# A change to a kernel

A Trainium2 kernel in Tile for eight cores. Each change is traced through the code before it is run; then its result is given, and at the end why.

## The inputs

From the reference program:

~~~python
kernel_name = 'mk_seq_preln_d1_jaxref_r8_53ecdb'
~~~

The reference program's inputs, by name, type and shape, before any split over the cores:

~~~text
L0_attn_input_states: bfloat16 [2, 512, 512]
L0_attn_in_proj_w: bfloat16 [18560, 512]
L0_attn_conv_w: bfloat16 [10240, 1, 4]
L0_attn_conv_b: bfloat16 [10240]
L0_attn_dt_bias: bfloat16 [128]
L0_attn_A_log: bfloat16 [128]
L0_attn_D: bfloat16 [128]
L0_attn_norm_w: bfloat16 [8192]
L0_attn_out_w: bfloat16 [512, 8192]
L0_ffn_w1: bfloat16 [1376, 512]
L0_ffn_w3: bfloat16 [1376, 512]
L0_ffn_w2: bfloat16 [512, 1376]
L0_ffn_lora_A1: bfloat16 [16, 512]
L0_ffn_lora_B1: bfloat16 [1376, 16]
L0_ffn_lora_A3: bfloat16 [16, 512]
L0_ffn_lora_B3: bfloat16 [1376, 16]
L0_ffn_lora_A2: bfloat16 [16, 1376]
L0_ffn_lora_B2: bfloat16 [512, 16]
~~~

## The kernel

This version passes the check below.

~~~python
import concourse.bass as bass
from concourse import mybir
from concourse.masks import make_identity
AF = mybir.ActivationFunctionType
ALU = mybir.AluOpType
BF = mybir.dt.bfloat16
F32 = mybir.dt.float32
GROUP = [list(range(8))]
ALL = ("core_a", "core_b", "hbm")
EPS = 1e-5
def input_shard_spec():
    return {
        "L0_attn_dt_bias": (ALL,),
        "L0_attn_A_log": (ALL,),
        "L0_attn_D": (ALL,),
        "L0_attn_norm_w": (ALL,),
        "L0_attn_out_w": (None, ALL),
    }
def kernel(tc, ins, outs):
    nc = tc.nc
    ins = {k: v[:] for k, v in ins.items()}
    V, S, G, PE, SY = nc.vector, nc.scalar, nc.gpsimd, nc.tensor, nc.sync
    x = ins["L0_attn_input_states"]
    w_in = ins["L0_attn_in_proj_w"]
    conv_w = ins["L0_attn_conv_w"]
    conv_b = ins["L0_attn_conv_b"]
    out = outs[0]
    pid = SY.partition_id()
    pidg = G.partition_id()
    with (
        tc.sbuf_pool(name="const", bufs=1) as cp,
        tc.sbuf_pool(name="work", bufs=2) as wp,
        tc.psum_pool(name="psum", bufs=1) as pp,
    ):
        def one(name):
            return pp.tile([128, 512], F32, tag="one", bufs=4, name=name)
        def big(name):
            return pp.tile([128, 1024], F32, tag="big", bufs=2, name=name)
        x_sb = cp.tile([128, 8, 512], BF, name="x_sb", tag="xp")
        xr = x.rearrange("b (a p) f -> p (b a) f", p=128)
        S.dma_start(out=x_sb[:, 0, :], in_=xr[:, 0, :])
        S.dma_start(out=x_sb[:, 1, :], in_=xr[:, 1, :])
        S.dma_start(out=x_sb[:, 2:4, :], in_=xr[:, 2:4, :])
        S.preload_act_table_set("natural_log_exp_and_others")
        wdtT = cp.tile([128, 4, 16], BF, name="wdtT")
        wbcT = cp.tile([128, 4, 256], BF, name="wbcT", tag="wbc")
        wxT = cp.tile([128, 4, 1024], BF, name="wxT", tag="wx")
        wgT = cp.tile([128, 4, 1024], BF, name="wgT", tag="wg")
        wdn = cp.tile([16, 512], BF, name="wdn")
        owT = cp.tile([128, 8, 512], BF, name="owT")
        cw = cp.tile([128, 10, 4], BF, name="cw")
        alog = cp.tile([128, 16], BF, name="alog")
        dtb = cp.tile([128, 16], BF, name="dtb")
        dsk = cp.tile([128, 16], BF, name="dsk")
        cbb = cp.tile([128, 10], BF, name="cbb")
        nw = cp.tile([128, 8], BF, name="nw")
        def load_x(q):
            SY.dma_start(out=x_sb[:, 2 * q:2 * q + 2, :], in_=xr[:, 2 * q:2 * q + 2, :])
        def load_wx(q):
            SY.dma_start_transpose(out=wxT[:, :, 512 * q:512 * q + 512],
                                   in_=w_in[bass.ds(8192 + pid * 1024 + 512 * q, 512), :])
        load_wx(0)
        load_x(2)
        load_x(3)
        load_wx(1)
        ident = cp.tile([128, 128], BF, name="ident")
        make_identity(nc, ident[:])
        ones = cp.tile([128, 128], BF, name="ones")
        V.memset(ones[:], 1.0)
        mhalf = cp.tile([128, 8], F32, name="mhalf")
        V.memset(mhalf[:], -0.5)
        epsc = cp.tile([128, 1], F32, name="epsc")
        V.memset(epsc[:], EPS)
        tri = cp.tile([128, 128], BF, name="tri")
        G.affine_select(out=tri[:], in_=ones[:], compare_op=ALU.is_ge, fill=0.0, base=0,
                        pattern=[[1, 128]], channel_multiplier=-1)
        tgt = cp.tile([128, 128], BF, name="tgt")
        G.affine_select(out=tgt[:], in_=ones[:], compare_op=ALU.is_gt, fill=0.0, base=0,
                        pattern=[[-1, 128]], channel_multiplier=1)
        G.dma_start(out=wdn[:], in_=w_in[bass.ds(18432 + pidg * 16, 16), :])
        for hh in range(2):
            G.dma_start(out=cw[:, 8 + hh, :], in_=conv_w[bass.ds(8192 + 1024 * hh + pidg * 128, 128), 0, :])
        G.dma_start(out=cw[:, 0:8, :],
                    in_=conv_w[bass.ds(pidg * 1024, 1024), 0, :].rearrange("(j p) k -> p j k", p=128))
        G.dma_start(out=dtb[:], in_=ins["L0_attn_dt_bias"].unsqueeze(0).to_broadcast([128, 16]))
        G.dma_start(out=alog[:], in_=ins["L0_attn_A_log"].unsqueeze(0).to_broadcast([128, 16]))
        for q in range(2):
            SY.dma_start_transpose(out=wbcT[:, :, 128 * q:128 * q + 128],
                                   in_=w_in[bass.ds(16384 + 1024 * q + pid * 128, 128), :])
        SY.dma_start(out=cbb[:, 0:8], in_=conv_b[bass.ds(pid * 1024, 1024)].rearrange("(j p) -> p j", p=128))
        for hh in range(2):
            SY.dma_start(out=cbb[:, 8 + hh:9 + hh], in_=conv_b[bass.ds(8192 + 1024 * hh + pid * 128, 128)].unsqueeze(1))
        SY.dma_start(out=nw[:], in_=ins["L0_attn_norm_w"].rearrange("(j p) -> p j", p=128))
        SY.dma_start(out=dsk[:], in_=ins["L0_attn_D"].unsqueeze(0).to_broadcast([128, 16]))
        SY.dma_start_transpose(out=wgT[:], in_=w_in[bass.ds(pid * 1024, 1024), :])
        SY.dma_start_transpose(out=owT[:], in_=ins["L0_attn_out_w"])
        w1T = cp.tile([128, 4, 1376], BF, name="w1T")
        w3T = cp.tile([128, 4, 1376], BF, name="w3T")
        aT = cp.tile([128, 4, 64], BF, name="aT")
        a2T = cp.tile([128, 11, 16], BF, name="a2T")
        bnat = cp.tile([128, 11, 64], BF, name="bnat")
        b2nat = cp.tile([128, 4, 16], BF, name="b2nat")
        SEG = [[0, 1, 2, 3, 4], [5, 6, 7]]
        xown = [cp.tile([16 * len(sg), 512], BF, name=f"xown{z}") for z, sg in enumerate(SEG)]
        sel = cp.tile([128, 5, 80], BF, name="sel")
        def load_ffn_a():
            SY.dma_start_transpose(out=w1T[:], in_=ins["L0_ffn_w1"])
            SY.dma_start_transpose(out=w3T[:], in_=ins["L0_ffn_w3"])
            SY.dma_start_transpose(out=aT[:, :, 0:16], in_=ins["L0_ffn_lora_A1"])
            SY.dma_start_transpose(out=aT[:, :, 32:48], in_=ins["L0_ffn_lora_A3"])
            SY.dma_start_transpose(out=a2T[:, 0:10, :], in_=ins["L0_ffn_lora_A2"][:, 0:1280])
            SY.dma_start_transpose(out=a2T[:, 10:11, :], in_=ins["L0_ffn_lora_A2"][:, 1248:1376])
        def load_ffn_b():
            w2T = cp.tile([128, 11, 512], BF, name="w2T", tag="w2")
            SY.dma_start_transpose(out=w2T[:, 0:10, :], in_=ins["L0_ffn_w2"][:, 0:1280])
            SY.dma_start_transpose(out=w2T[:, 10:11, :], in_=ins["L0_ffn_w2"][:, 1248:1376])
            for c0, nm in ((0, "L0_ffn_lora_B1"), (32, "L0_ffn_lora_B3")):
                SY.dma_start(out=bnat[:, 0:10, c0:c0 + 16], in_=ins[nm][0:1280, :].rearrange("(t p) r -> p t r", p=128))
                SY.dma_start(out=bnat[:, 10, c0:c0 + 16], in_=ins[nm][1248:1376, :])
            SY.dma_start(out=b2nat[:], in_=ins["L0_ffn_lora_B2"].rearrange("(t p) r -> p t r", p=128))
            for z, sg in enumerate(SEG):
                for e, i in enumerate(sg):
                    b, c = divmod(i, 4)
                    SY.dma_start(out=xown[z][16 * e:16 * e + 16, :], in_=x[b, bass.ds(128 * c + pid * 16, 16), :])
            return w2T
        rx = cp.tile([128, 3, 2048], BF, name="rx", tag="w2")
        zero = cp.tile([128, 512], BF, name="zero")
        V.memset(zero[:], 0.0)
        rx2 = cp.tile([128, 2048], BF, name="rx2", tag="part0")
        trix = rx[:, 0, :].rearrange("p (t h) -> p t h", h=16)
        diag = cp.tile([128, 16, 128], BF, name="diag")
        V.memset(aT[:], 0.0)
        V.memset(bnat[:], 0.0)
        cwf = cp.tile([128, 40], F32, name="cwf")
        cbf = cp.tile([128, 10], F32, name="cbf")
        nwf = cp.tile([128, 8], F32, name="nwf")
        xnT = cp.tile([128, 4, 1024], BF, name="xnT", tag="xnT")
        mv = cp.tile([128, 8, 2], F32, name="mv")
        rs = cp.tile([128, 8], F32, name="rs")
        lst = {}
        def ln_st(i):
            lst[i] = wp.tile([128, 6], F32, name="st", bufs=4)
            V.bn_stats(out=lst[i][:], in_=x_sb[:, i, :])
        def ln_ag(q):
            for i in (2 * q, 2 * q + 1):
                V.bn_aggr(out=mv[:, i, :], in_=lst[i][:])
        def ln_rs(q):
            sl = slice(2 * q, 2 * q + 2)
            S.activation(rs[:, sl], mv[:, sl, 1], AF.Ln, bias=epsc[:, 0:1])
            S.activation(rs[:, sl], rs[:, sl], AF.Exp, scale=-0.5)
        def ln_norm(q):
            xn = wp.tile([128, 2, 512], BF, name="xn", tag="xdt")
            for z, i in enumerate((2 * q, 2 * q + 1)):
                V.tensor_scalar(xn[:, z, :], x_sb[:, i, :], mv[:, i, 0:1], rs[:, i:i + 1], ALU.subtract, ALU.mult)
            lst["xn", q] = xn
        def ln_tp(q):
            xn = lst["xn", q]
            for z, i in enumerate((2 * q, 2 * q + 1)):
                pt = pp.tile([128, 2048], BF, tag="big", bufs=2, name="ptx")
                for k in range(4):
                    PE.transpose(pt[:, 128 * k:128 * k + 128], xn[:, z, 128 * k:128 * k + 128], ident[:])
                lst["pt", i] = pt
        def ln_cp(i, cp_):
            cp_(xnT[:, :, 128 * i:128 * i + 128], lst["pt", i][:, 0:512].rearrange("p (k t) -> p k t", k=4))
        E_ = mybir.EngineType
        region = tc.manual_schedule(engines={E_.PE, E_.DVE, E_.Activation, E_.Pool})
        region.__enter__()
        pre = [cp.tile([128, 10, 516], BF, name=f"pre{b}", tag=f"pre{b}") for b in range(2)]
        for b in range(2):
            V.memset(pre[b][:, :, 0:3], 0.0)
        G.tensor_copy(cwf[:], cw[:].rearrange("p j k -> p (j k)"))
        for j in range(32, 40):
            G.tensor_scalar(diag[:, j - 24, :], ident[:], cwf[:, j:j + 1], None, ALU.mult)
        G.tensor_copy(cbf[:], cbb[:])
        G.tensor_copy(nwf[:], nw[:])
        pw = one("pwarm")
        for i in range(12):
            PE.matmul(pw[:], ones[:], zero[:], start=True, stop=True)
        ln_st(0)
        ln_st(1)
        ln_ag(0)
        ln_rs(0)
        ln_st(2)
        ln_norm(0)
        ln_tp(0)
        ln_cp(0, S.copy)
        ln_st(3)
        ln_ag(1)
        ln_cp(1, V.tensor_copy)
        ln_rs(1)
        ln_norm(1)
        ptd = pp.tile([128, 1024], BF, tag="one", bufs=4, name="ptd")
        for k in range(4):
            PE.transpose(ptd[:, 16 * k:16 * k + 16], wdn[:, 128 * k:128 * k + 128], ident[0:16, 0:16])
        S.copy(wdtT[:].rearrange("p k h -> p (k h)"), ptd[:, 0:64])
        def proj(b, j, act=False):
            ps = one("pproj")
            for k in range(4):
                lhsT = wxT[:, k, 128 * j:128 * j + 128] if j < 8 else wbcT[:, k, 128 * (j - 8):128 * (j - 7)]
                PE.matmul(ps[:], lhsT, xnT[:, k, 512 * b:512 * b + 512], start=(k == 0), stop=(k == 3))
            if act:
                S.copy(pre[b][:, j, 3:515], ps[:])
            else:
                V.tensor_copy(pre[b][:, j, 3:515], ps[:])
        pp4 = {}
        def proj_half(j, h):
            if h == 0:
                pp4[j] = one("pproj")
            for k in range(4):
                PE.matmul(pp4[j][:, 256 * h:256 * h + 256], wxT[:, k, 128 * j:128 * j + 128],
                          xnT[:, k, 256 * h:256 * h + 256], start=(h == 0 and k == 0), stop=(k == 3),
                          skip_group_check=True)
            if h == 1:
                (S.copy if j else V.tensor_copy)(pre[0][:, j, 3:515], pp4[j][:])
        proj_half(0, 0)
        proj_half(1, 0)
        ln_tp(1)
        ln_cp(2, V.tensor_copy)
        ln_cp(3, S.copy)
        proj_half(2, 0)
        ln_st(4)
        ln_st(5)
        ln_ag(2)
        ln_rs(2)
        proj_half(3, 0)
        ln_st(6)
        ln_st(7)
        ln_ag(3)
        ln_rs(3)
        ln_norm(2)
        ln_norm(3)
        for j in range(4):
            proj_half(j, 1)
        ln_tp(2)
        ln_cp(4, S.copy)
        ln_cp(5, S.copy)
        ln_tp(3)
        ln_cp(6, V.tensor_copy)
        ln_cp(7, S.copy)
        pdt = one("pdt")
        proj(0, 4, True)
        V.tensor_copy(trix, tri[:].unsqueeze(2).to_broadcast([128, 128, 16]))
        for i in range(8):
            for k in range(4):
                PE.matmul(pdt[:, 16 * i:16 * i + 16], xnT[:, k, 128 * i:128 * i + 128], wdtT[:, k, :],
                          start=(k == 0), stop=(k == 3))
        v = cp.tile([128, 8, 16], F32, name="v")
        na = cp.tile([128, 8, 16], F32, name="na")
        dt = cp.tile([128, 8, 16], F32, name="dt")
        dtbf = cp.tile([128, 8, 16], BF, name="dtbf")
        aexp = cp.tile([128, 16], F32, name="aexp")
        dA = cp.tile([128, 8, 16], F32, name="dA")
        dAh = cp.tile([128, 8, 16], BF, name="dAh")
        dAl = cp.tile([128, 8, 16], BF, name="dAl")
        S.activation(aexp[:], alog[:], AF.Exp)
        V.tensor_tensor(v[:], pdt[:, 0:128].rearrange("p (c h) -> p c h", c=8),
                        dtb[:].unsqueeze(1).to_broadcast([128, 8, 16]), ALU.add)
        V.scalar_tensor_tensor(na[:], v[:], -1.0, v[:], ALU.mult, ALU.min)
        S.activation(na[:], na[:], AF.Exp)
        S.activation(na[:], na[:], AF.Ln, bias=1.0)
        V.scalar_tensor_tensor(dt[:], v[:], 0.0, na[:], ALU.max, ALU.add)
        V.scalar_tensor_tensor(dA[:], dt[:], -1.0, aexp[:].unsqueeze(1).to_broadcast([128, 8, 16]),
                               ALU.mult, ALU.mult)
        V.tensor_copy(dAh[:], dA[:])
        dec = cp.tile([128, 3, 128], F32, name="dec")
        ecum = dec[:, 0, :].rearrange("p (c h) -> p c h", c=8)
        wst = cp.tile([128, 8, 16], BF, name="wst")
        cdec = cp.tile([128, 8, 16], BF, name="cdec")
        def decays():
            pcu = one("pcu")
            for m, lt in enumerate((tri, tgt, ones)):
                for z, d in enumerate((dAh, dAl)):
                    PE.matmul(pcu[:, 128 * m:128 * m + 128], lt[:], d[:].rearrange("p c h -> p (c h)"),
                              start=(z == 0), stop=(z == 1))
            S.activation(dec[:].rearrange("p m f -> p (m f)"), pcu[:, 0:384], AF.Exp)
        def decays2():
            V.tensor_tensor(wst[:], dec[:, 1, :].rearrange("p (c h) -> p c h", c=8), dt[:], ALU.mult)
            V.tensor_copy(cdec[:], dec[:, 2, :].rearrange("p (c h) -> p c h", c=8))
        L = cp.tile([128, 8, 16, 128], BF, name="L")
        Rs = {}
        def mk_R(c):
            R = (rx2[:] if c % 3 == 2 else rx[:, 1 + c % 3, :]).rearrange("p (t h) -> p t h", h=16)
            eng = G if c in (4, 7) else V
            eng.tensor_tensor(R, trix, dAh[:, c, :].unsqueeze(1).to_broadcast([128, 128, 16]), ALU.mult)
            Rs[c] = R
        def diff(c, hf):
            R = Rs[c]
            pd = big("pd")
            for q in (2 * hf, 2 * hf + 1):
                PE.matmul(pd[:, 512 * (q % 2):512 * (q % 2) + 512], tgt[:],
                          R[:, 32 * q:32 * q + 32, :].rearrange("p t h -> p (t h)"), start=True, stop=True)
            S.activation(L[:, c, :, 64 * hf:64 * hf + 64].rearrange("p h t -> p t h"),
                         pd[:].rearrange("p (t h) -> p t h", h=16), AF.Exp)
        bT = cp.tile([64, 11, 128], BF, name="bT")
        b2T = cp.tile([16, 512], BF, name="b2T")
        st_ = {}
        tc_ = {}
        def conv_ta(b, j, pool=False, dve=False):
            if j == 0:
                tc_[b] = cp.tile([128, 8, 512], BF, name=f"ct{b}", tag=("xp", "wx")[b])
            t1 = wp.tile([128, 512], BF, name="t1", bufs=3)
            if pool:
                G.tensor_scalar(t1[:], pre[b][:, j, 1:513], cwf[:, 4 * j + 1:4 * j + 2], None, ALU.mult)
            else:
                S.activation(t1[:], pre[b][:, j, 1:513], AF.Copy, scale=cwf[:, 4 * j + 1:4 * j + 2])
            if dve:
                V.tensor_scalar(tc_[b][:, j, :], pre[b][:, j, 0:512], cwf[:, 4 * j:4 * j + 1], cbf[:, j:j + 1],
                                ALU.mult, ALU.add)
            else:
                S.activation(tc_[b][:, j, :], pre[b][:, j, 0:512], AF.Identity, scale=cwf[:, 4 * j:4 * j + 1],
                             bias=cbf[:, j:j + 1])
            tc_["p"].append((b, j, t1))
        def conv_tb():
            for b, j, t1 in tc_["p"]:
                V.tensor_tensor(tc_[b][:, j, :], tc_[b][:, j, :], t1[:], ALU.add)
            tc_["p"] = []
        def conv_pa(j):
            t1 = wp.tile([128, 512], BF, name="t1", bufs=3)
            G.tensor_scalar(t1[:], pre[0][:, j, 1:513], cwf[:, 4 * j + 1:4 * j + 2], None, ALU.mult)
            tc_["t1", j] = t1
        def conv_da(j):
            if j == 0:
                tc_[0] = cp.tile([128, 8, 512], BF, name="ct0", tag="xp")
            ct = tc_[0][:, j, :]
            V.tensor_scalar(ct, pre[0][:, j, 0:512], cwf[:, 4 * j:4 * j + 1], cbf[:, j:j + 1], ALU.mult, ALU.add)
            V.scalar_tensor_tensor(ct, pre[0][:, j, 2:514], cwf[:, 4 * j + 2:4 * j + 3], ct, ALU.mult, ALU.add)
            V.tensor_tensor(ct, ct, tc_["t1", j][:], ALU.add)
        tc_["p"] = []
        def conv_ua(j):
            if j == 0:
                tc_["u"] = cp.tile([128, 8, 384], BF, name="ct2", tag="pre0")
            S.activation(tc_["u"][:, j, :], pre[1][:, j, 130:514], AF.Copy, scale=cwf[:, 4 * j + 2:4 * j + 3])
        def conv_ub(j):
            ct = tc_[1][:, j, 128:512]
            V.tensor_tensor(ct, ct, tc_["u"][:, j, :], ALU.add)
        def conv_bc_pe(b):
            for m in range(2):
                ps = one("pbc")
                for k in range(4):
                    PE.matmul(ps[:], diag[:, 8 + 4 * m + k, :], pre[b][:, 8 + m, k:k + 512],
                              start=(k == 0), stop=(k == 3))
                st_["pbc", b, m] = ps
        def conv_bc_act(b):
            for m, nm in ((0, "BT"), (1, "CT")):
                t = cp.tile([128, 512], BF, name=f"{nm}{b}")
                S.activation(t[:], st_["pbc", b, m][:], AF.Silu, bias=cbf[:, 8 + m:9 + m])
                st_[nm, b] = t
        def bc2(b):
            bn = cp.tile([128, 4, 128], BF, name=f"Bn{b}")
            gm = cp.tile([128, 4, 128], BF, name=f"gm{b}")
            BT, CT = st_["BT", b], st_["CT", b]
            pt = pp.tile([128, 1024], BF, tag="one", bufs=4, name="ptb")
            for c in range(4):
                PE.transpose(pt[:, 128 * c:128 * c + 128], BT[:, 128 * c:128 * c + 128], ident[:])
            V.tensor_copy(bn[:].rearrange("p c n -> p (c n)"), pt[:, 0:512])
            pG = one("pG")
            for c in range(4):
                tsl = slice(128 * c, 128 * c + 128)
                PE.matmul(pG[:, tsl], BT[:, tsl], CT[:, tsl], start=True, stop=True)
            V.tensor_tensor(gm[:], pG[:].rearrange("p (c t) -> p c t", c=4),
                            tri[:].unsqueeze(1).to_broadcast([128, 4, 128]), ALU.mult)
            st_["Bn", b], st_["gm", b] = bn, gm
        def conv_x_pe(i):
            b, c = divmod(i, 4)
            for hf in range(2):
                ps = one("pcv")
                for jj in range(4):
                    j = 4 * hf + jj
                    o = ps[:, 128 * jj:128 * jj + 128]
                    PE.matmul(o, tc_[b][:, j, 128 * c:128 * c + 128], ident[:], start=(jj == 0), stop=False,
                              skip_group_check=True)
                    PE.matmul(o, pre[b][:, j, 128 * c + 3:128 * c + 131], diag[:, j, :],
                              start=False, stop=True, skip_group_check=True)
                st_["pcv", i, hf] = ps
        def conv_x_act(i):
            xt = wp.tile([128, 64, 16], BF, name="xt", bufs=2)
            for hf in range(2):
                S.activation(xt[:, :, 8 * hf:8 * hf + 8].rearrange("p q h -> p h q"),
                             st_["pcv", i, hf][:].rearrange("p (h q) -> p h q", h=8), AF.Silu)
            st_["xt", i] = xt
        def conv_x(i):
            conv_x_pe(i)
            conv_x_act(i)
        def gate(i, hf):
            if hf == 0:
                st_["sg", i] = wp.tile([128, 1024], BF, name="sg", bufs=3)
            sg = st_["sg", i]
            ps = one("pg")
            for k in range(4):
                PE.matmul(ps[:], xnT[:, k, 128 * i:128 * i + 128], wgT[:, k, 512 * hf:512 * hf + 512],
                          start=(k == 0), stop=(k == 3))
            S.activation(sg[:, 512 * hf:512 * hf + 512], ps[:], AF.Silu)
        def hb(ap):
            return ap.unsqueeze(1).to_broadcast([128, 64, 16])
        def h3(ap):
            return ap.rearrange("p (h q) -> p h q", h=16)
        def mk_M(i):
            b, c = divmod(i, 4)
            V.tensor_tensor(L[:, i], L[:, i], st_["gm", b][:, c, :].unsqueeze(1).to_broadcast([128, 16, 128]),
                            ALU.mult)
        def mk_xdt(i):
            xdt = wp.tile([128, 64, 16], BF, name="xdt")
            V.tensor_tensor(xdt[:], st_["xt", i][:], hb(dtbf[:, i, :]), ALU.mult)
            st_["xdt", i] = xdt
        def mk_xw(i, eng):
            if i % 4 < 3:
                xw = wp.tile([128, 64, 16], BF, name="xw")
                eng.tensor_tensor(xw[:], st_["xt", i][:], hb(wst[:, i, :]), ALU.mult)
                st_["xw", i] = xw
        def mk_xd(i):
            xd = wp.tile([128, 16, 64], BF, name="xd")
            G.tensor_tensor(xd[:], st_["xt", i][:].rearrange("p q h -> p h q"),
                            dsk[:].unsqueeze(2).to_broadcast([128, 16, 64]), ALU.mult)
            st_["xd", i] = xd
        def mk_sd(i):
            b, c = divmod(i, 4)
            if 0 < c < 3:
                st_["sn", i] = wp.tile([128, 1024], BF, name="sn")
                G.tensor_tensor(h3(st_["sn", i][:]), h3(st_["S", b][:]),
                                cdec[:, i, :].unsqueeze(2).to_broadcast([128, 16, 64]), ALU.mult)
        def inter(i):
            b, c = divmod(i, 4)
            if c == 0:
                return
            pi = big("pi")
            for hf in range(2):
                PE.matmul(pi[:, 512 * hf:512 * hf + 512], st_["CT", b][:, 128 * c:128 * c + 128],
                          st_["S", b][:, 512 * hf:512 * hf + 512], start=True, stop=True)
            z = wp.tile([128, 1024], BF, name="z", bufs=1)
            V.tensor_tensor(h3(z[:]), h3(pi[:]), ecum[:, i, :].unsqueeze(2).to_broadcast([128, 16, 64]), ALU.mult)
            st_["z", i] = z
        def intra(i):
            py = big("py")
            M, xdt = L[:, i], st_["xdt", i]
            for h in range(16):
                PE.matmul(py[:, 64 * h:64 * h + 64], M[:, h, :], xdt[:, :, h], start=True, stop=True)
            st_["py", i] = py[:]
        def comb_y(i, mid=None):
            xd = st_["xd", i][:].rearrange("p h q -> p (h q)")
            y = L[:, i, 0:8, :].rearrange("p h t -> p (h t)")
            V.tensor_tensor(y, st_["py", i], st_["z", i][:] if i % 4 else xd, ALU.add)
            if i % 4 and mid:
                mid()
            if i % 4:
                V.tensor_tensor(y, y, xd, ALU.add)
        def comb_g(i):
            y = L[:, i, 0:8, :].rearrange("p h t -> p (h t)")
            V.tensor_tensor(y, y, st_["sg", i][:], ALU.mult)
            st_["g", i] = y
        def state_pe(i):
            b, c = divmod(i, 4)
            if c == 3:
                return
            st_["pst", i] = []
            for hf in range(2):
                ps = one("pst")
                PE.matmul(ps[:], st_["Bn", b][:, c, :],
                          st_["xw", i][:, :, 8 * hf:8 * hf + 8].rearrange("p q h -> p h q"),
                          start=True, stop=True)
                st_["pst", i].append(ps)
        def state_add(i):
            b, c = divmod(i, 4)
            if c == 3:
                return
            sn = st_["sn", i] if c > 0 else wp.tile([128, 1024], BF, name="sn")
            for hf in range(2):
                hs = slice(512 * hf, 512 * hf + 512)
                if c > 0:
                    V.tensor_tensor(sn[:, hs], st_["pst", i][hf][:], sn[:, hs], ALU.add)
                else:
                    S.copy(sn[:, hs], st_["pst", i][hf][:])
            st_["S", b] = sn
        def tr_g(i):
            g = st_["g", i]
            gT = L[:, i, 8:16, :].rearrange("p h t -> p (h t)")
            st_["gT", i] = gT
            if i in (1, 2):
                SY.dma_start_transpose(out=L[:, i, 8:16, :], in_=g)
                return
            pt = pp.tile([128, 1024], BF, tag="one", bufs=4, name="ptg")
            for j in range(8):
                PE.transpose(pt[:, 128 * j:128 * j + 128], g[:, 128 * j:128 * j + 128], ident[:])
            S.copy(gT, pt[:])
        def ssq(i):
            ss = wp.tile([128, 2], F32, name="ss")
            S.activation(st_["sg", i][:], st_["g", i], AF.Square, accum_out=ss[:, 0:1])
            st_["ss", i] = ss
        def rstd(i):
            ss = st_["ss", i]
            G.tensor_scalar(ss[:, 1:2], ss[:, 0:1], 1.0 / 1024, EPS, ALU.mult, ALU.add)
            G.tensor_tensor(ss[:, 1:2], ss[:, 1:2], mhalf[:, 0:1], ALU.pow)
        def outproj(i):
            b, c = divmod(i, 4)
            gT, ss = st_["gT", i], st_["ss", i]
            if i == 4:
                part[1] = cp.tile([128, 4, 512], BF, name="part1", tag="xp")
            halves = ((0, 256), (256, 512)) if i == 7 else ((0, 512),)
            for n0, n1 in halves:
                po = one("po")
                for j in range(8):
                    PE.matmul(po[:, 0:n1 - n0], gT[:, 128 * j:128 * j + 128], owT[:, j, n0:n1],
                              start=(j == 0), stop=(j == 7))
                if n0:
                    V.tensor_scalar(part[b][:, c, n0:n1], po[:, 0:n1 - n0], ss[:, 1:2], None, ALU.mult)
                else:
                    S.activation(part[b][:, c, n0:n1], po[:, 0:n1 - n0], AF.Copy, scale=ss[:, 1:2])
        part = [cp.tile([128, 4, 512], BF, name="part0", tag="part0"), None]
        every = {}
        mine = [cp.tile([16 * len(sg), 512], BF, name=f"mine{z}", tag=f"mine{z}") for z, sg in enumerate(SEG)]
        def exchange(c0, n):
            if c0 == 0:
                st_["recv"] = cp.tile([128, 8, 512], BF, name="recv", tag="pre0")
            dst, b = st_["recv"][:, c0:c0 + n, :], c0 // 4
            with tc.collective(replica_groups=GROUP, shared_outs=[dst], sems=1) as cc:
                (rsem,) = cc.sems
                inc = cc.remote_dma_broadcast_einops(dst, part[b][:, c0 % 4:c0 % 4 + n, :], remote_sem=rsem,
                                                     rearrange="R (S a) c f -> S (R a) c f", sizes={"S": 8})
                cc.wait_inc(rsem, inc, acquire=[dst])
        def lora_prep():
            pt = pp.tile([128, 1024], BF, tag="one", bufs=4, name="ptl")
            for t in range(8):
                PE.transpose(pt[0:64, 128 * t:128 * t + 128], bnat[:, t, :], ident[:])
            V.tensor_copy(bT[:, 0:8, :].rearrange("p t f -> p (t f)"), pt[0:64, :])
            pt = pp.tile([128, 1024], BF, tag="one", bufs=4, name="ptl")
            for t in range(3):
                PE.transpose(pt[0:64, 128 * t:128 * t + 128], bnat[:, 8 + t, :], ident[:])
            for t in range(4):
                PE.transpose(pt[0:16, 384 + 128 * t:512 + 128 * t], b2nat[:, t, :], ident[:])
            V.tensor_copy(bT[:, 8:11, :].rearrange("p t f -> p (t f)"), pt[0:64, 0:384])
            V.tensor_scalar(b2T[:], pt[0:16, 384:896], 2.0, None, ALU.mult)
        def mk_sel():
            G.memset(a2T[0:32, 10, :], 0.0)
            G.memset(w2T[0:32, 10, :], 0.0)
            G.memset(sel[:], 0.0)
            G.tensor_copy(sel[:, 0, 0:16], ident[:, 0:16])
            for r in range(1, 8):
                G.tensor_tensor(sel[:, 0, 0:16], sel[:, 0, 0:16], ident[:, 16 * r:16 * r + 16], ALU.add)
            for c in range(1, 5):
                G.tensor_copy(sel[:, c, 16 * c:16 * c + 16], sel[:, 0, 0:16])
        def ffn_a1(z):
            n = len(SEG[z])
            N = 16 * n
            ps = one("pr")
            PE.matmul(ps[0:N, :], ident[0:N, 0:N], xown[z][:], start=True, stop=False)
            for c in range(n):
                PE.matmul(ps[0:N, :], sel[:, c, 0:N], st_["recv"][:, SEG[z][c], :], start=False, stop=(c == n - 1))
            x1 = wp.tile([N, 512], F32, name="x1")
            st = wp.tile([N, 6], F32, name="st2")
            m2 = wp.tile([N, 4], F32, name="m2")
            V.bn_stats(out=st[:], in_=ps[0:N, :])
            V.bn_aggr(out=m2[:, 0:2], in_=st[:])
            V.tensor_scalar(m2[:, 2:3], m2[:, 1:2], EPS, None, ALU.add)
            G.tensor_tensor(m2[:, 3:4], m2[:, 2:3], mhalf[0:N, 0:1], ALU.pow)
            S.copy(x1[:], ps[0:N, :])
            st_["x1", z], st_["lnp", z] = x1, (ps, m2)
        def ffn_r1(e):
            if e < 0:
                st_["pr1"] = [big("pra"), big("prb")]
            for h, p in enumerate(st_["pr1"]):
                hs = slice(256 * h, 256 * h + 256)
                if e < 0:
                    PE.matmul(p[0:48, 0:256], ident[0:48, 0:48], xown[1][:, hs], start=True, stop=False,
                              skip_group_check=True)
                else:
                    PE.matmul(p[0:48, 0:256], sel[:, e, 0:48], st_["recv"][:, 5 + e, hs], start=False,
                              stop=(e == 2), skip_group_check=True)
        def ffn_n1():
            st = wp.tile([48, 2, 6], F32, name="st2b", bufs=1)
            m2 = wp.tile([48, 4], F32, name="m2")
            for h, p in enumerate(st_["pr1"]):
                V.bn_stats(out=st[:, h, :], in_=p[0:48, 0:256])
            V.bn_aggr(out=m2[:, 0:2], in_=st[:])
            V.tensor_scalar(m2[:, 2:3], m2[:, 1:2], EPS, None, ALU.add)
            G.tensor_tensor(m2[:, 3:4], m2[:, 2:3], mhalf[0:48, 0:1], ALU.pow)
            nm = wp.tile([48, 1], F32, name="nmean", bufs=1)
            xc = wp.tile([48, 512], BF, name="xn2")
            S.activation(nm[:], m2[:, 0:1], AF.Copy, scale=-1.0)
            S.activation(xc[:, 256:512], st_["pr1"][1][0:48, 0:256], AF.Identity, bias=nm[:, 0:1])
            V.tensor_scalar(xc[:, 0:256], st_["pr1"][0][0:48, 0:256], m2[:, 0:1], None, ALU.subtract)
            dg = wp.tile([48, 48], BF, name="dgrs", bufs=1)
            V.tensor_scalar(dg[:], ident[0:48, 0:48], m2[:, 3:4], None, ALU.mult)
            st_["xc"], st_["dg"] = xc, dg
        def ffn_t1():
            pt = pp.tile([128, 1024], BF, tag="one", bufs=4, name="pt2")
            for k in range(4):
                PE.transpose(pt[:, 48 * k:48 * k + 48], st_["xc"][:, 128 * k:128 * k + 128], ident[0:48, 0:48])
            pb = one("prs")
            PE.matmul(pb[:, 0:48], ones[0:48, :], st_["dg"][:], start=True, stop=True)
            rb = wp.tile([128, 48], F32, name="rsb", bufs=1)
            S.copy(rb[:], pb[:, 0:48])
            xT = wp.tile([128, 4, 48], BF, name="xT21", bufs=1)
            st_["xT", 1] = xT
            V.tensor_tensor(xT[:], pt[:, 0:192].rearrange("p (k t) -> p k t", k=4),
                            rb[:].unsqueeze(1).to_broadcast([128, 4, 48]), ALU.mult)
        def ffn_a1n(z):
            N = 16 * len(SEG[z])
            ps, m2 = st_["lnp", z]
            xn = wp.tile([N, 512], BF, name="xn2")
            if z == 0:
                G.tensor_scalar(m2[:, 2:3], m2[:, 0:1], m2[:, 3:4], -1.0, ALU.mult, ALU.mult)
                S.activation(xn[:], ps[0:N, :], AF.Identity, scale=m2[:, 3:4], bias=m2[:, 2:3])
            else:
                V.tensor_scalar(xn[:], ps[0:N, :], m2[:, 0:1], m2[:, 3:4], ALU.subtract, ALU.mult)
            st_["xn2", z] = xn
        def ffn_a2(z):
            N = 16 * len(SEG[z])
            xn = st_["xn2", z]
            pt = pp.tile([128, 1024], BF, tag="one", bufs=4, name="pt2")
            for k in range(4):
                PE.transpose(pt[:, N * k:N * k + N], xn[:, 128 * k:128 * k + 128], ident[0:N, 0:N])
            xT = wp.tile([128, 4, N], BF, name=f"xT2{z}", bufs=1)
            st_["xT", z] = xT
            V.tensor_copy(xT[:].rearrange("p k t -> p (k t)"), pt[:, 0:4 * N])
        def ffn_low(z):
            N = 16 * len(SEG[z])
            xT = st_["xT", z]
            pl = one("pl")
            for k in range(4):
                PE.matmul(pl[0:64, 0:N], aT[:, k, :], xT[:, k, :], start=(k == 0), stop=(k == 3))
            low = wp.tile([64, N], BF, name="low")
            if z == 0:
                S.activation(low[:], pl[0:64, 0:N], AF.Copy, scale=2.0)
            else:
                V.tensor_scalar(low[:], pl[0:64, 0:N], 2.0, None, ALU.mult)
            st_["low", z] = low
            st_["gT2", z] = wp.tile([128, 11, N], BF, name=f"gT2{z}", bufs=1)
        def ffn_h(z, g0, g1, mid=None):
            N = 16 * len(SEG[z])
            xT, low, gT = st_["xT", z], st_["low", z], st_["gT2", z]
            n = g1 - g0
            ph = {}
            sl = wp.tile([128, 512], BF, name="sl", bufs=1)
            for nm, wT, r0 in (("h1", w1T, 0), ("h3", w3T, 32)):
                ph[nm] = one("p" + nm)
                for t in range(g0, g1):
                    f0 = 128 * t if t < 10 else 1248
                    o = ph[nm][:, N * (t - g0):N * (t - g0) + N]
                    for k in range(4):
                        PE.matmul(o, wT[:, k, f0:f0 + 128], xT[:, k, :], start=(k == 0 and t == g0), stop=False,
                                  skip_group_check=True)
                for t in range(g0, g1):
                    o = ph[nm][:, N * (t - g0):N * (t - g0) + N]
                    PE.matmul(o, bT[r0:r0 + 16, t, :], low[r0:r0 + 16, :], start=False, stop=True,
                              skip_group_check=True)
                if nm == "h1":
                    S.activation(sl[:, 0:n * N], ph["h1"][:, 0:n * N], AF.Silu)
                    if mid:
                        mid()
            V.tensor_tensor(gT[:, g0:g1, :].rearrange("p t f -> p (t f)"), ph["h3"][:, 0:n * N],
                            sl[:, 0:n * N], ALU.mult)
        def ffn_hh(z, nm, *ms):
            N = 16 * len(SEG[z])
            xT, low, gT = st_["xT", z], st_["low", z], st_["gT2", z]
            wT, r0 = (w1T, 0) if nm == "h1" else (w3T, 32)
            for m in ms:
                g0, g1 = ((0, 6), (6, 11))[m]
                ph = one("p" + nm)
                for t in range(g0, g1):
                    f0 = 128 * t if t < 10 else 1248
                    o = ph[:, N * (t - g0):N * (t - g0) + N]
                    for k in range(4):
                        PE.matmul(o, wT[:, k, f0:f0 + 128], xT[:, k, :], start=(k == 0 and t == g0), stop=False,
                                  skip_group_check=True)
                for t in range(g0, g1):
                    o = ph[:, N * (t - g0):N * (t - g0) + N]
                    PE.matmul(o, bT[r0:r0 + 16, t, :], low[r0:r0 + 16, :], start=False, stop=True,
                              skip_group_check=True)
                p = ph[:, 0:N * (g1 - g0)]
                if nm == "h1":
                    sl = wp.tile([128, 512], BF, name=f"sl{m}", tag="sg", bufs=3)
                    S.activation(sl[:, 0:N * (g1 - g0)], p, AF.Silu)
                    st_["sl", m] = sl
                else:
                    V.tensor_tensor(gT[:, g0:g1, :].rearrange("p t f -> p (t f)"), p,
                                    st_["sl", m][:, 0:N * (g1 - g0)], ALU.mult)
        def ffn_w2(z, g0, g1):
            N = 16 * len(SEG[z])
            gT = st_["gT2", z]
            if g0 == 0:
                if z == 0:
                    p = one("p2")
                    st_["pb", z] = [p[:, N * k:N * k + N] for k in range(4)]
                else:
                    p0, p1 = one("p2a"), one("p2b")
                    st_["pb", z] = [p[:, N * k:N * k + N] for p in (p0, p1) for k in range(2)]
                    st_["pbh"] = [p0, p1]
                st_["pbt", z] = p if z == 0 else None
            for t in range(g0, g1):
                for k in range(4):
                    PE.matmul(st_["pb", z][k], w2T[:, t, 128 * k:128 * k + 128], gT[:, t, :],
                              start=(t == 0 and k in ((0,) if z == 0 else (0, 2))), stop=False, skip_group_check=True)
        def ffn_w2l(z):
            N = 16 * len(SEG[z])
            pl = one("pl2")
            for t in range(11):
                PE.matmul(pl[0:16, 0:N], a2T[:, t, :], st_["gT2", z][:, t, :], start=(t == 0), stop=(t == 10))
            low2 = wp.tile([16, N], BF, name="low2")
            (V.tensor_copy if z == 1 else S.copy)(low2[:], pl[0:16, 0:N])
            st_["low2", z] = low2
        def out_l(z):
            for k in range(4):
                PE.matmul(st_["pb", z][k], b2T[:, 128 * k:128 * k + 128], st_["low2", z][:], start=False, stop=True,
                          skip_group_check=True)
        def out_y(z):
            N = 16 * len(SEG[z])
            yT = wp.tile([128, 4 * N], BF, name="yT", tag="xw")
            if z == 0:
                S.copy(yT[:], st_["pbt", 0][:, 0:4 * N])
            else:
                S.copy(yT[:, 0:2 * N], st_["pbh"][0][:, 0:2 * N])
                V.tensor_copy(yT[:, 2 * N:4 * N], st_["pbh"][1][:, 0:2 * N])
            st_["yT", z] = yT
        def out_t(z):
            N = 16 * len(SEG[z])
            yT = st_["yT", z]
            if z == 1:
                for k in range(4):
                    PE.matmul(st_["pr1"][k // 2][0:N, 128 * (k % 2):128 * (k % 2) + 128], yT[:, N * k:N * k + N],
                              ident[:], start=False, stop=True, skip_group_check=True)
                return
            pt = pp.tile([128, 1024], BF, tag="one", bufs=4, name="pto")
            for k in range(4):
                PE.transpose(pt[0:N, 128 * k:128 * k + 128], yT[:, N * k:N * k + N], ident[:])
            st_["pto", z] = pt
        def out_m(z):
            N = 16 * len(SEG[z])
            if z == 0:
                V.tensor_tensor(mine[z][:], st_["pto", z][0:N, 0:512], st_["x1", z][:], ALU.add)
            else:
                S.copy(mine[z][:, 0:256], st_["pr1"][0][0:N, 0:256])
                V.tensor_copy(mine[z][:, 256:512], st_["pr1"][1][0:N, 0:256])
        def gather(z, parts):
            every[z] = cp.tile([16 * len(SEG[z]), 8, 512], BF, name=f"every{z}", tag=("wg", "wx")[z])
            ev = [every[z][16 * e:16 * (e + n), :, :] for e, n in parts]
            with tc.collective(replica_groups=GROUP, shared_outs=ev, sems=len(parts)) as cc:
                inc = [cc.remote_dma_broadcast_einops(o, mine[z][16 * e:16 * (e + n), :], remote_sem=sm,
                                                      repeat="R p f -> S p R f")
                       for o, (e, n), sm in zip(ev, parts, cc.sems)]
                for o, sm, n in zip(ev, cc.sems, inc):
                    cc.wait_inc(sm, n, acquire=[o])
            for e, i in enumerate(SEG[z]):
                b, c = divmod(i, 4)
                (S if i == 6 else SY).dma_start(out=out[b, 128 * c:128 * c + 128, :].rearrange("(r a) f -> a r f", r=8),
                             in_=every[z][16 * e:16 * e + 16, :, :])
        mk_R(0)
        proj(0, 5, True)
        proj(0, 6, True)
        proj(0, 7)
        for j in range(3):
            conv_pa(j)
        for j in range(8):
            G.tensor_scalar(diag[:, j, :], ident[:], cwf[:, 4 * j + 3:4 * j + 4], None, ALU.mult)
        V.tensor_tensor(dAl[:], dA[:], dAh[:], ALU.subtract)
        mk_R(1)
        order = [(0, j) for j in (8, 9)] + [(1, j) for j in range(10)]
        for c in range(8):
            for hf in range(2):
                diff(c, hf)
                if order and (hf == 0 or c % 2 == 0):
                    b, j = order.pop(0)
                    proj(b, j, act=(j % 2 == 1))
            if c + 3 < 8:
                mk_R(c + 3)
            if c == 0:
                decays()
                mk_R(2)
                V.tensor_copy(dtbf[:], dt[:])
            if c == 1:
                decays2()
            conv_da(c)
            if 1 <= c <= 5:
                conv_pa(c + 2)
        u4 = cp.tile([128, 8, 128], BF, name="u4", tag="wbc")
        G.tensor_tensor(u4[:], pre[1][:, 0:8, 2:130], cw[:, 0:8, 2:3].to_broadcast([128, 8, 128]), ALU.mult)
        conv_bc_pe(0)
        load_ffn_a()
        w2T = load_ffn_b()
        def scale_ow(j0, j1):
            for j in range(j0, j1):
                V.tensor_scalar(owT[:, j, :], owT[:, j, :], nwf[:, j:j + 1], None, ALU.mult)
        def scale_ow_act(j0, j1):
            for j in range(j0, j1):
                S.activation(owT[:, j, :], owT[:, j, :], AF.Copy, scale=nwf[:, j:j + 1])
        scale_ow(0, 4)
        conv_x_pe(0)
        conv_bc_act(0)
        conv_x_act(0)
        scale_ow_act(4, 6)
        bc2(0)
        gate(0, 0)
        mk_M(0)
        mk_xdt(0)
        mk_xw(0, V)
        mk_M(1)
        conv_ta(1, 0, True, True)
        mk_xd(0)
        conv_ta(1, 1, True, True)
        gate(0, 1)
        for i in range(7):
            if i == 0:
                conv_x(1)
                mk_xw(1, G)
            inter(i)
            intra(i)
            if i in (1, 2):
                pyc = L[:, i, 8:16, :].rearrange("p h t -> p (h t)")
                S.copy(pyc, st_["py", i])
                st_["py", i] = pyc
            for j in {1: (3,), 2: (4, 5)}.get(i, ()):
                conv_ta(1, j)
            if i > 0:
                outproj(i - 1)
            if i == 6:
                exchange(4, 2)
            comb_y(i)
            comb_g(i)
            if i < 4:
                state_pe(i)
            if i == 2:
                conv_bc_pe(1)
                conv_bc_act(1)
            if i > 0:
                conv_x(i + 1)
                mk_xw(i + 1, G)
            if i >= 4:
                state_pe(i)
            if i == 2:
                conv_tb()
                conv_ta(1, 6, True)
                conv_ta(1, 7, True)
            state_add(i)
            if i not in (0, 3):
                ssq(i)
            if i > 0:
                mk_M(i + 1)
            mk_xdt(i + 1)
            if i == 0:
                scale_ow_act(6, 8)
                conv_ta(1, 2, True, True)
            if i < 3:
                conv_tb()
            if i == 2:
                V.tensor_tensor(tc_[1][:, :, 0:128], tc_[1][:, :, 0:128], u4[:], ALU.add)
            gate(i + 1, 0)
            if i == 6:
                mk_xd(7)
            if i in (0, 3):
                gate(i + 1, 1)
                tr_g(i)
                ssq(i)
            if i in (0, 3):
                mk_xd(i + 1)
                rstd(i)
            else:
                rstd(i)
                if i < 6:
                    mk_xd(i + 1)
            mk_sd(i + 1)
            if i not in (0, 3):
                tr_g(i)
                gate(i + 1, 1)
            if i == 2:
                bc2(1)
                for j in range(5):
                    conv_ua(j)
            if i == 3:
                mk_sel()
                for j in range(5, 8):
                    conv_ua(j)
                for j in range(8):
                    conv_ub(j)
            if i == 4:
                exchange(0, 4)
                lora_prep()
            if i == 6:
                ffn_a1(0)
        inter(7)
        intra(7)
        ffn_a1n(0)
        outproj(6)
        exchange(6, 1)
        comb_y(7, mid=lambda: ffn_a2(0))
        ffn_r1(-1)
        ffn_low(0)
        comb_g(7)
        ffn_h(0, 0, 6, mid=lambda: (tr_g(7), ssq(7), rstd(7), ffn_r1(0)))
        outproj(7)
        exchange(7, 1)
        ffn_r1(1)
        ffn_hh(0, "h1", 1)
        ffn_r1(2)
        ffn_n1()
        ffn_hh(0, "h3", 1)
        ffn_w2(0, 0, 6)
        ffn_t1()
        ffn_w2(0, 6, 9)
        ffn_w2l(0)
        ffn_w2(0, 9, 11)
        out_l(0)
        out_y(0)
        ffn_low(1)
        ffn_hh(1, "h1", 0)
        out_t(0)
        out_m(0)
        gather(0, [(0, 5)])
        ffn_hh(1, "h1", 1)
        ffn_hh(1, "h3", 0, 1)
        ffn_w2(1, 0, 6)
        ffn_w2l(1)
        ffn_w2(1, 6, 11)
        out_l(1)
        out_y(1)
        out_t(1)
        out_m(1)
        gather(1, [(0, 1), (1, 1), (2, 1)])
        region.__exit__(None, None, None)
~~~

## The check

Each version is built for the chip and then run in the instruction-level simulator with its race detector on. The run must end, and the outputs must be finite and agree with the reference within bounds. A version can fail by a data race, a semaphore race, a deadlock, NaN or inf, wrong values, a read of memory that it has not written, or a refusal by the build. The simulator fills memory that was never written with NaN and refuses most reads of bytes that still belong to an earlier tile. Tile gives a tile its slot at its first write; tiles of one tag take their slots in the order in which the code first writes them, while other ready work may be reordered; a deadlock over slots is found when the kernel is built.

## Change 1, to the kernel above

~~~diff
--- before.py
+++ after.py
@@ -145,7 +145,7 @@
             for i in (2 * q, 2 * q + 1):
                 V.bn_aggr(out=mv[:, i, :], in_=lst[i][:])
         def ln_rs(q):
-            sl = slice(2 * q, 2 * q + 2)
+            sl = slice(2 * q, 2 * q + (2 if q < 2 else 4))
             S.activation(rs[:, sl], mv[:, sl, 1], AF.Ln, bias=epsc[:, 0:1])
             S.activation(rs[:, sl], rs[:, sl], AF.Exp, scale=-0.5)
         def ln_norm(q):
@@ -186,9 +186,15 @@
         ln_cp(0, S.copy)
         ln_st(3)
         ln_ag(1)
-        ln_cp(1, V.tensor_copy)
         ln_rs(1)
+        ln_cp(1, S.copy)
+        ln_st(4)
         ln_norm(1)
+        ln_st(5)
+        ln_st(6)
+        ln_st(7)
+        ln_ag(2)
+        ln_ag(3)
         ptd = pp.tile([128, 1024], BF, tag="one", bufs=4, name="ptd")
         for k in range(4):
             PE.transpose(ptd[:, 16 * k:16 * k + 16], wdn[:, 128 * k:128 * k + 128], ident[0:16, 0:16])
@@ -211,29 +217,24 @@
                           xnT[:, k, 256 * h:256 * h + 256], start=(h == 0 and k == 0), stop=(k == 3),
                           skip_group_check=True)
             if h == 1:
-                (S.copy if j else V.tensor_copy)(pre[0][:, j, 3:515], pp4[j][:])
+                S.copy(pre[0][:, j, 3:515], pp4[j][:])
         proj_half(0, 0)
         proj_half(1, 0)
         ln_tp(1)
-        ln_cp(2, V.tensor_copy)
+        ln_cp(2, S.copy)
         ln_cp(3, S.copy)
         proj_half(2, 0)
-        ln_st(4)
-        ln_st(5)
-        ln_ag(2)
+        proj_half(3, 0)
+        proj_half(0, 1)
+        proj_half(1, 1)
         ln_rs(2)
-        proj_half(3, 0)
-        ln_st(6)
-        ln_st(7)
-        ln_ag(3)
-        ln_rs(3)
         ln_norm(2)
         ln_norm(3)
-        for j in range(4):
-            proj_half(j, 1)
+        proj_half(2, 1)
+        proj_half(3, 1)
         ln_tp(2)
         ln_cp(4, S.copy)
-        ln_cp(5, S.copy)
+        ln_cp(5, V.tensor_copy)
         ln_tp(3)
         ln_cp(6, V.tensor_copy)
         ln_cp(7, S.copy)
~~~

### Trace

1. The hunks in order.
   - `ln_rs`: the slice becomes `2 * q + (2 if q < 2 else 4)`. It touches `mv` and `rs`, both with 8 entries in the middle or last dim.
   - First schedule hunk: `ln_cp(1)` moves after `ln_rs(1)` and from Vector to Scalar. `ln_st(4..7)`, `ln_ag(2)` and `ln_ag(3)` are pulled up around `ln_norm(1)`. Touched: tag `st` (bufs=4), `x_sb` blocks 4 to 7, `mv` rows 4 to 7, PSUM tag `big`.
   - `proj_half`: the j = 0 evacuation to `pre[0]` goes from Vector to Scalar.
   - Last hunk part: `ln_cp(2)` to Scalar and `ln_cp(5)` to Vector. `ln_rs(3)` is dropped and `ln_rs(2)` moved. `proj_half(0, 1)` and `proj_half(1, 1)` now sit ahead of `ln_norm(2)`.

2. The slice. For q = 0 it is 0:2, for q = 1 it is 2:4, for q = 2 it is 4:8. `ln_rs(3)` would give 6:10, but no call of it remains: the calls are 0, 1 and 2. `mv` is `[128, 8, 2]` and `rs` is `[128, 8]`, so 4:8 fits. `ln_norm(3)` reads `rs[:, 6:7]` and `rs[:, 7:8]`. Who writes them now? `ln_rs(2)` does, with both the Ln and the in-place Exp over 4:8. Its input is `mv[:, 4:8, 1]`, written by `ln_ag(2)` (rows 4, 5) and `ln_ag(3)` (rows 6, 7), both issued earlier in the code. Every element read has a writer. The operand `mv[:, sl, 1]` is a strided SBUF read of 4 elements instead of 2, with an unchanged bias pointer. The formula per element is the same, so the values do not change.

3. Tag `st`, four slots. Trips: `st`0 and `st`1 are read by `ln_ag(0)`; `st`2 and `st`3 by `ln_ag(1)`. The new Vector order is st0, st1, ag0, st2, norm0, st3, ag1, st4, norm1, st5, st6, st7, ag2, ag3. Tile 4 needs slot 0, whose last reader is in `ag0`; tile 5 needs slot 1, likewise. Tiles 6 and 7 need the slots of 2 and 3, last read in `ag1`. All readers stand before the new writers in Vector order. Can four live tiles at `ag2` exceed the tag? Tiles 4, 5, 6 and 7 are exactly four, so no wait on a later release arises. The dictionary keys are the block numbers, so no `lst[i]` is overwritten before its read.

4. Vector now stalls earlier on x. `ln_st(4)` reads `x_sb[:, 4, :]`, loaded by `load_x(2)`; blocks 6 and 7 come from `load_x(3)`. Could those loads depend on Vector work further down? They sit on the Sync queue after `load_wx(0)` only, their source is an input, and `x_sb` is the first holder of tag `xp` (`ct0` follows much later). `wxT` is likewise the first holder of `wx`. No cycle runs through them; the cost is time only.

5. PSUM tag `big`, two slots, each `ptx` being 2048 bf16, 4 KiB, two banks. `ln_tp(0)` takes both slots as pt0 and pt1. `ln_tp(1)` takes pt2 and pt3, which need `ln_cp(0)` and `ln_cp(1)` done, both on Scalar now. The Scalar order there is rs0, cp0, rs1, cp1, the `wdtT` copy, cp2, cp3.
   - rs1 waits for `ag1` on Vector. Vector reaches `ag1` after norm0 (which needs rs0) and st3, neither of which needs cp1.
   - cp1 waits for the transposes of `ln_tp(0)`, which need norm0.
   - PE then runs the `ptd` transposes, `proj_half(0, 0)` and `proj_half(1, 0)` (needing cp0 and cp1 for columns 0:256 of `xnT`), then `ln_tp(1)`, needing norm1. Norm1 stands in Vector after st4 and needs rs1.

   Every wait points to something earlier in the order of the code, so the chain ends.

6. The later half. PE order: `proj_half(2, 0)`, (3,0), (0,1), (1,1), (2,1), (3,1), `ln_tp(2)`, `proj` not yet, `ln_tp(3)`. Half 1 reads `xnT[:, k, 256:512]`, written by cp2 and cp3, both Scalar and ahead in the code. Scalar next: copies of `pp4[0]` and `pp4[1]`, then rs2, then copies of `pp4[2]` and `pp4[3]`, cp4, cp7. The suspicion: does Scalar, held at rs2 for `ag3`, block something that Vector needs for `ag3`? Between st4 and `ag3` Vector needs rs1 (norm1) and x data only. Rs1 is far ahead of rs2, so this closes.
   - Norm2 reuses slot 0 of tag `xdt` (bufs 2), last read by `ln_tp(0)`; norm3 reuses slot 1, last read by `ln_tp(1)`. PE reaches `ln_tp(1)` before anything that needs norm2.
   - pt4 and pt5 need cp2 and cp3; pt6 needs cp4 on Scalar; pt7 needs cp5 on Vector. Vector runs cp5 after norm3, then cp6, which waits for `ln_tp(3)`. For pt7, PE waits for cp5, which precedes cp6, so there is no cycle.

7. PSUM tag `one`, four slots. First writes: `pwarm`, `ptd`, `pproj`0, 1, 2, 3, then `proj(0, 4)` and `pdt`. pp2 takes the `pwarm` slot, which has no reader. pp3 takes a slot freed by the `wdtT` copy, which is on Scalar before cp2. `proj(0, 4)` needs the slot of pp0, released by its copy on Scalar. Four open `pp4` tiles fill the tag until then, and nothing between `proj_half(3, 0)` and the copies asks for a fifth, since `ln_tp` uses `big`.

8. Accumulation flags. `start=(h == 0 and k == 0)` sets the clearing matmul once per tile. The Trainium skill's PSUM page says a matmul with `first_mm` clears the whole 2 KiB bank's bits in the quadrants written, and later ones overwrite where the bit is clear. So for j = 0, half 0 clears and adds over 0:256, and half 1 overwrites then adds over 256:512. Each `pp4[j]` is `[128, 512]` F32, one bank of its own, so interleaving j = 0..3 in the new order leaves this intact.

9. Engine moves. Scalar reading PSUM bf16 (cp1, cp2) and fp32 (`pp4[0]`), and Vector reading bf16 PSUM (cp5), are legal reads under the same page, with SBUF outputs in bf16. Could one bank see two engines at once? Each copy reads its own tile, after the PE writes into that tile; Tile's same-bank tracking orders them. The `pre[0]` write at 3:515 is disjoint from the memset columns 0:3. The `mv` rows written by `ag2` (4, 5) do not overlap rows 2:4 read by `ln_rs(1)`.

10. Weighing. No element is left unwritten, no slot wait points forward in any engine's order, and the arithmetic per element is the same. The riskiest new access is `ln_norm(3)` reading `rs` 6 and 7 with `ln_rs(3)` gone. It closes at `sl = slice(2 * q, 2 * q + (2 if q < 2 else 4))` with `ln_ag(3)` already placed before `ln_rs(2)`. The forecast is that this version passes.

Verdict before the run: it passes the check (chance of passing: 95 in 100).

### Result

The version passed the check.

## Why change 1 passed

A near version read memory that it had not written, or went out of bounds:

~~~text
concourse.bass_interp.WorkerFailure: Worker process crashed during simulation: 1 (exit code 1), 2 (exit code 1), 3 (exit code 1), 4 (exit code 1), 5 (exit code 1), 6 (exit code 1), 7 (exit code 1), 8 (exit code 1)
Worker 1 raised RuntimeError: Attempt to read data for sbuf tensor rs_179 (id: 43) accessed memory that's uninitialized
(The other workers' errors are in this exception's `raised`, and on stderr.)
~~~

From that version to this one:

~~~diff
--- before.py
+++ after.py
@@ -196,6 +196,4 @@
         ln_ag(2)
         ln_ag(3)
-        ln_norm(2)
-        ln_norm(3)
         ptd = pp.tile([128, 1024], BF, tag="one", bufs=4, name="ptd")
         for k in range(4):
@@ -231,4 +229,6 @@
         proj_half(1, 1)
         ln_rs(2)
+        ln_norm(2)
+        ln_norm(3)
         proj_half(2, 1)
         proj_half(3, 1)
~~~

The break was closest at `rs`, columns 4 to 7. In the passing version `ln_rs(2)` runs over `slice(2 * q, 2 * q + 4)`, that is 4:8, and is coded before `ln_norm(2)` and `ln_norm(3)`, whose scalar operand is `rs[:, i:i + 1]` for i = 4 to 7. `ln_ag(2)` and `ln_ag(3)` come before it, so the `mv` rows exist too. Tile then orders Vector's reads behind Scalar's Ln and Exp writes.

The near version coded both norms right after `ln_ag(3)`, ahead of `ln_rs(2)`. In code order nothing had yet written those four columns, so there was no earlier write for the read to wait on. The simulator stopped with "Attempt to read data for sbuf tensor rs_179 (id: 43) accessed memory that's uninitialized". The message names the tensor, not the instruction; likely the reader is the `V.tensor_scalar` of `ln_norm(2)`, the first to touch column 4.

The rule comes from the code's order and the message: a read coded before its only writer has nothing to wait for. The kernel before the change coded `ln_rs(2)` and `ln_rs(3)` before both norms, which protected it. Hunks 1 and 2 move the norms back behind the write.

On a chip. No chip run of this version is shown, and a pass in the simulator leaves that open.

The trace in hindsight. Steps 2 and 10 decided it: they name `rs` 6 and 7 as the risky bytes and `ln_rs(2)` as the writer. They place `ln_ag(3)` ahead of `ln_rs(2)`, but never say outright that `ln_rs(2)` is coded ahead of `ln_norm(2)`, the one order that the near version broke.

Recounted: slices 0:2, 2:4 and 4:8; four live `st` tiles in four slots; `ptx` at 4 KiB in two slots; the Vector, Scalar and PE orders of steps 3, 5 and 6. The pass settles, for the simulator, the slot doubts over `st`, `big` and `one` and the interleaved `pp4` accumulation.

To carry over. When a helper that writes several columns is merged or moved, check for each column that the widened writer is coded before its first reader, not merely that some writer exists.
